# A change to a kernel

A Trainium2 kernel in raw Bass. Each change is traced through the code before it is run; then its result is given, and at the end why.

## The inputs

The reference program's inputs, by name, type and shape:

~~~text
L0_attn_x: float32 [16, 512, 128]
L0_attn_M_init: float32 [128, 128]
L0_attn_eta_w: float32 [128]
L0_attn_eta_b: float32 [1]
L0_attn_alpha_w: float32 [128]
L0_attn_alpha_b: float32 [1]
L0_attn_gate_w: float32 [128]
L0_attn_gate_b: float32 [1]
L0_attn_vg_w1: float32 [128, 128]
L0_attn_vg_w2: float32 [128, 128]
L0_ffn_Wq: float32 [128, 128]
L0_ffn_bq: float32 [128]
L0_ffn_Wk: float32 [128, 128]
L0_ffn_bk: float32 [128]
L0_ffn_Wv: float32 [128, 128]
L0_ffn_bv: float32 [128]
L0_ffn_Wo: float32 [128, 128]
L0_ffn_bo: float32 [128]
L0_ffn_router_w: float32 [128, 1]
L0_ffn_router_b: float32 [1]
L0_ffn_W1: float32 [4, 128, 512]
L0_ffn_b1: float32 [4, 512]
L0_ffn_W2: float32 [4, 512, 128]
L0_ffn_b2: float32 [4, 128]
L0_ffn_ln1_g: float32 [128]
L0_ffn_ln1_b: float32 [128]
L0_ffn_ln2_g: float32 [128]
L0_ffn_ln2_b: float32 [128]
~~~

## The kernel

This version passes the check below. Parts that the changes do not touch are left out, as marked.

~~~python
from collections import namedtuple
from contextlib import ExitStack
import concourse.bass as bass
from concourse import mybir
F32 = mybir.dt.float32
BF16 = mybir.dt.bfloat16
I32 = mybir.dt.int32
ACT = mybir.ActivationFunctionType
ALU = mybir.AluOpType
# ... lines 10 to 15 stand in the diff
Inputs = namedtuple("Inputs", _ATTN + _FFN)
def column(ap):
# ... lines 18 to 24 stand in the diff
    NCH = S // CH
    HALVES = P // CH
    TPB = S // P
    CW = CH + 1
    G = 2
    GB = B // G
    QUARTERS = 4
    STRIP = 32
    STRIPS = P // STRIP
    TQ = TILES // QUARTERS
    with ExitStack() as ctx:
        def sb(name, shape, dt=F32):
            return ctx.enter_context(nc.sbuf_tensor(name, shape, dt))
        def sem(name):
            return ctx.enter_context(nc.semaphore(name))
# ... lines 40 to 42 left out
        coef_keep = sb("coef_keep", [P, NCH, B])
        coef_err = sb("coef_err", [P, NCH, B])
        w1t = sb("w1t", [P, D])
        w2t = sb("w2t", [P, D])
        minit_t = sb("minit_t", [P, D])
        with ExitStack() as c2:
            def sb2(name, shape, dt=F32):
# ... lines 50 to 56 stand in the diff
            rstd = sb2("rstd", [P, TILES])
            neghalf = sb2("neghalf", [P, TILES])
            sumsq = sb2("sumsq", [P, 3, TILES])
            kinv = sb2("kinv", [P, TILES])
            halfmask = sb2("halfmask", [P, HALVES])
            key_w = sb2("key_w", [P, TILES, 2, HALVES])
            vecs = sb2("vecs", [P, 3])
            gate_rep = sb2("gate_rep", [P, P])
            token_rep = sb2("token_rep", [P, 2, STRIP])
            strips = sb2("strips", [P, STRIPS])
            select = sb2("select", [P, STRIPS, P])
            strip_bias = sb2("strip_bias", [P, 1])
            sig_sum = sb2("sig_sum", [P, B // 2, NCH])
            biases = sb2("biases", [P, 3])
            raw_w = sb2("raw_w", [P, 3, D])
            sig = sb2("sig", [P, B // 2, S])
            gate = sb2("gate", [P, B, NCH])
            alpha = sb2("alpha", [P, B, NCH])
            eta = sb2("eta", [P, B, NCH])
            ps_t = c2.enter_context(nc.psum_tensor("ps_t", [P, 2, S], F32))
            ps_g = c2.enter_context(nc.psum_tensor("ps_g", [P, 2, S], F32))
            ps_k = c2.enter_context(nc.psum_tensor("ps_k", [P, TILES, 2, HALVES], F32))
            ps_w = c2.enter_context(nc.psum_tensor("ps_w", [P, 4, P], F32))
            ps_b = c2.enter_context(nc.psum_tensor("ps_means", [P, STRIPS, B // 2, NCH], F32))
            x_in = [sem2(f"x_in{q}") for q in range(QUARTERS)]
            w_in = sem2("w_in")
            consts = sem2("consts")
# ... lines 84 to 106 left out
            block = c2.enter_context(nc.Block())
            x_rows = io.x.rearrange("b s d -> (b s) d").rearrange("(i p) d -> p i d", p=P)
# ... lines 109 to 112 left out
            def _(sp):
                for q in range(QUARTERS):
                    sp.dma_start(x_tok[:, quarter(q), :], x_rows[:, quarter(q), :]).then_inc(x_in[q], 16)
                later_loads(sp)
            @block.scalar
            def _(act):
                for n, w in enumerate((io.M_init, io.vg_w1, io.vg_w2)):
                    act.dma_start(raw_w[:, n, :], w).then_inc(w_in, 16)
                for n, (w, b) in enumerate(((io.eta_w, io.eta_b), (io.alpha_w, io.alpha_b), (io.gate_w, io.gate_b))):
                    act.dma_start(vecs[:, n:n + 1], column(w)).then_inc(w_in, 16)
                    act.dma_start(biases[:, n:n + 1], on_all(b, 1)).then_inc(w_in, 16)
                act.wait_ge(w_in, 16 * 9)
                for k in range(STRIPS):
                    strip = slice(k * STRIP, (k + 1) * STRIP)
                    act.activation(strip_bias[strip, :], biases[strip, k % 2:k % 2 + 1], ACT.Copy).then_inc(bias_done, 1)
                def spread(b, r):
                    act.wait_ge(t_done, b + 1)
                    at = slice(b, b + 1) if b.__class__ is int else bass.ds(b, 1)
                    act.activation(xhat[:, at, :, 0:CH], ps_t[:, r, :].rearrange("p (a c t) -> p a c t", a=1, t=CH),
                                   ACT.Copy).then_inc(xhat_done, 1)
# ... lines 133 to 151 left out
            def _(pool):
                pool.memset(ident[:], 0.0).then_inc(consts, 1)
                pool.memset(ones[:], 1.0).then_inc(consts, 1)
# ... lines 155 to 158 left out
                pool.affine_select(out=ident[:], in_=ident[:], compare_op=ALU.not_equal, fill=1.0, base=0,
# ... lines 160 to 169 left out
                for q in range(QUARTERS):
# ... lines 171 to 178 left out
                    pool.tensor_scalar(sumsq[:, 2, at], sumsq[:, 1, at], float(D), 1e-10, ALU.mult, ALU.max)\
                        .then_inc(sumsq_step, 1)
                    pool.wait_ge(sumsq_step, 3 * q + 3)
                    pool.tensor_tensor(kinv[:, at], sumsq[:, 2, at], neghalf[:, at], ALU.pow).then_inc(kinv_done, 1)
                    halves = halfmask[:].rearrange("p (a h) -> p a h", a=1).broadcast_to([P, TQ, HALVES])
                    pool.wait_ge(kinv_done, q + 1)
                    pool.tensor_tensor(key_w[:, at, 0, :], kinv[:, at].rearrange("p (i a) -> p i a", a=1)
# ... lines 186 to 191 stand in the diff
                    pe.wait_ge(key_w_done, 2 * (b * TPB // TQ) + 2)
                    for i in range(b * TPB, (b + 1) * TPB):
                        mm = pe.matmul(ps_k[:, i].rearrange("p k h -> p (k h)"), xn[:, i, :],
                                       key_w[:, i].rearrange("p k h -> p (k h)"), start=True, stop=True)
                    if b == B - 1:
                        mm.then_inc(key_mm, 1)
# ... lines 198 to 208 left out
                for b in range(B):
# ... lines 210 to 212 left out
                    for j in range(TPB):
                        mm = pe.transpose(ps_t[:, b % 2, j * P:(j + 1) * P], xn[:, b * TPB + j, :], ident[:])
                    mm.then_inc(t_done, 1)
                    if b == 0:
                        pe.wait_ge(w_in, 16 * 9)
                        for n in range(3):
                            mm = pe.transpose(ps_w[:, n, :], raw_w[:, n, :], ident[:])
# ... lines 220 to 235 left out
            def _(dve):
                def statistics(q):
                    dve.wait_ge(x_in[q], 16)
                    for i in range(q * TQ, (q + 1) * TQ):
                        dve.bn_stats(stats[:, i, :], x_tok[:, i, :]).then_inc(stat_done, 1)
# ... lines 241 to 246 left out
                def normalise(q):
                    dve.wait_ge(rstd_done, q + 1)
                    for i in range(q * TQ, (q + 1) * TQ):
                        ins = dve.tensor_scalar(xn[:, i, :], x_tok[:, i, :], meanvar[:, i, 0:1], rstd[:, i:i + 1],
# ... lines 251 to 254 left out
                for q in range(QUARTERS):
# ... lines 256 to 258 left out
                    if q == 0:
# ... lines 260 to 262 left out
                        dve.tensor_scalar(gate_rep[:], ones[:], vecs[:, 2:3], None, ALU.mult).then_inc(rep_done, 1)
                        for n in range(2):
                            dve.tensor_scalar(token_rep[:, n, :], ones[:, 0:STRIP], vecs[:, n:n + 1], None, ALU.mult)\
                               .then_inc(rep_done, 1)
                        for k in range(STRIPS):
                            dve.tensor_scalar(select[:, k, :], ones[:], strips[:, k:k + 1], None, ALU.mult)\
# ... lines 269 to 293 left out
        with ExitStack() as c3:
            def sb3(name, shape, dt=F32):
                return c3.enter_context(nc.sbuf_tensor(name, shape, dt))
            def sems(name):
                return [c3.enter_context(nc.semaphore(f"{name}{g}")) for g in range(G)]
            y = sb3("y", [P, G, GB, CH])
            hid = sb3("hid", [P, G, GB * CH])
            lead = sb3("lead", [P, G, GB])
            hsum = sb3("hsum", [P, G, GB])
            err = sb3("err", [P, G, GB])
            err_s = sb3("err_s", [P, G, GB])
            diag = sb3("diag", [P, G, GB, D])
            mta = sb3("mta", [P, B, D])
            sq = sb3("sq", [P, G, 2, D])
            ssq = sb3("ssq", [P, G, GB])
            norm2 = sb3("norm2", [P, G, GB])
            norm = sb3("norm", [P, G, GB])
            norm_inv = sb3("norm_inv", [P, G, GB])
            scale = sb3("scale", [P, G, GB])
            keep = sb3("keep", [P, G, GB])
            half = sb3("half", [P, GB])
            ps_y = [c3.enter_context(nc.psum_tensor(f"ps_y{g}", [P, 2, 512], F32)) for g in range(G)]
            ps_h = [c3.enter_context(nc.psum_tensor(f"ps_h{g}", [P, 512], F32)) for g in range(G)]
            ps_v = [c3.enter_context(nc.psum_tensor(f"ps_v{g}", [P, 512], F32)) for g in range(G)]
            start_done = c3.enter_context(nc.semaphore("start_done"))
# ... lines 319 to 323 left out
            norm_mm, norm_c, norm_done, ninv_a, ninv_b, scale_done = (
                sems(n) for n in ("norm_mm", "norm_c", "norm_done", "ninv_a", "ninv_b", "scale_done"))
            block = c3.enter_context(nc.Block())
# ... lines 327 to 334 left out
            def at(c):
                return slice(c, c + 1) if c.__class__ is int else bass.ds(c, 1)
            @block.tensor
            def _(pe):
# ... lines 339 to 342 left out
                def sums(g, c):
                    pe.wait_ge(hsum_done[g], c + 1)
                    pe.matmul(ps_h[g][:, 0:GB], w2t[:], hsum[:, g], start=True, stop=True).then_inc(hs_mm[g], 1)
                def body(c, first, last):
                    for g in range(G):
                        if not first:
                            pe.wait_ge(ssq_done[g], c * GB)
                            pe.matmul(ps_h[g][:, 0:GB], ones[:], ssq[:, g, :], start=True, stop=True).then_inc(norm_mm[g], 1)
                            if g == G - 1:
# ... lines 352 to 357 left out
                    for g in range(G):
                        pe.wait_ge(y_done[g], c + 1)
                        pe.matmul(ps_h[g][:], w1t[:], y[:, g].rearrange("p b t -> p (b t)"), start=True, stop=True)\
                          .then_inc(h_mm[g], 1)
                    if not last:
                        sums(0, c)
                    second(0, c + 1)
# ... lines 365 to 371 stand in the diff
                                mm = pe.matmul(ps_y[g][:, k, :], ones[:],
# ... lines 373 to 390 stand in the diff
                            act.wait_ge(v_mm[g], c)
                        act.activation(hid[:, g], ps_h[g][:], ACT.Silu).then_inc(h_done[g], 1)
                steps(nc.scalar, body)
            @block.gpsimd
            def _(pool):
                pool.memset(half[:], 0.5).then_inc(start_done, 1)
                def body(c, first, last):
                    if not first:
                        for g in range(G):
                            pool.wait_ge(norm_c[g], c)
                            pool.tensor_tensor(norm[:, g], norm2[:, g], half[:], ALU.pow).then_inc(norm_done[g], 1)
                    for g in range(G):
                        if last:
                            continue
                        if not first:
# ... lines 406 to 413 left out
                        pool.tensor_tensor(mta[:, g * GB:(g + 1) * GB, :], mt[:, g * GB:(g + 1) * GB, :],
                                           factor.rearrange("p (b a) -> p b a", a=1).broadcast_to([P, GB, D]),
# ... lines 416 to 419 left out
            def _(dve):
                dve.wait_ge(start_done, 1)
                dve.tensor_copy(mt[:], minit_t[:].rearrange("p (a d) -> p a d", a=1).broadcast_to([P, B, D]))\
                   .then_inc(start_done, 1)
                def outputs(g, c, done):
                    dve.wait_ge(v_mm[g], done)
                    dve.wait_ge(y_done[g], done)
                    dve.tensor_tensor(vg_t[:, g * GB:(g + 1) * GB, bass.ds(c * CH, CH)],
# ... lines 428 to 437 stand in the diff
                        if not first:
                            dve.wait_ge(norm_done[g], c)
                            dve.tensor_scalar(norm_inv[:, g], norm[:, g], 1e-6, None, ALU.add).then_inc(ninv_a[g], 1)
                            dve.wait_ge(ninv_a[g], c)
                            dve.reciprocal(norm_inv[:, g], norm_inv[:, g]).then_inc(ninv_b[g], 1)
                            dve.wait_ge(ninv_b[g], c)
# ... lines 444 to 448 left out
                        if first:
                            dve.tensor_copy(out_y, y_part(g, 0, CH)).then_inc(y_done[g], 1)
                            dve.tensor_copy(out_lead, y_part(g, CH, CW)).then_inc(lead_done[g], 1)
                        else:
                            if g == G - 1:
# ... lines 454 to 456 left out
                            dve.tensor_tensor(out_y, y_part(g, 0, CH), s.broadcast_to([P, 2, HB, CH]), ALU.mult)\
                               .then_inc(y_done[g], 1)
                            dve.tensor_tensor(out_lead, y_part(g, CH, CW), s, ALU.mult).then_inc(lead_done[g], 1)
                    def error(g):
                        dve.wait_ge(hs_mm[g], c + 1)
                        dve.wait_ge(lead_done[g], c + 1)
                        dve.scalar_tensor_tensor(out=err[:, g], in0=ps_h[g][:, 0:GB], scalar=1.0 / CH, in1=lead[:, g],
# ... lines 464 to 468 left out
                        dve.tensor_tensor(diag[:, g], ident[:].rearrange("p (a d) -> p a d", a=1).broadcast_to([P, GB, D]),
                                          err_s[:, g].rearrange("p (b a) -> p b a", a=1).broadcast_to([P, GB, D]),
                                          ALU.mult).then_inc(diag_done[g], 1)
                    def update(g):
                        dve.wait_ge(mta_done[g], c + 1)
                        if not first:
# ... lines 475 to 482 left out
                    if not last:
                        for g in range(G):
# ... lines 485 to 488 left out
                    outputs(0, c, c + 1)
                    if last:
                        outputs(1, c, c + 1)
                    else:
                        update(0)
                        update(1)
# ... lines 495 to 517 stand in the diff
            ("k", 15, 2), ("v", 17, 2), ("mx0", 19, 1), ("o0", 21, 0), ("o1", 23, 0), ("rk", 27, -1), ("o2", 29, 0))
    MIDDLE = 18
    LOOP_FROM, LOOP_TO = 2, 14
    FIRST, LAST = -2, B
    def valid(i, d):
        return 0 <= i + d < B
    def uses_before(i, name):
        order = [n for n, _, _ in MISC]
        if i.__class__ is int:
# ... lines 527 to 529 left out
    def used(i, name):
        if i.__class__ is int and not valid(i, [d for n, _, d in MISC if n == name][0]):
# ... lines 532 to 535 left out
    def wait(engine, semaphore, value):
        if value.__class__ is not int or value > 0:
            engine.wait_ge(semaphore, value)
# ... lines 539 to 546 left out
        for i in range(LOOP_TO, LAST + 1):
            body(i, i % 2)
    def on(i, d):
        return i.__class__ is not int or valid(i, d)
    sp_passed, pool_passed, _ = passed_by
    with ExitStack() as ctx:
        def sb(name, shape, dt=F32):
# ... lines 554 to 560 stand in the diff
        vareps = sb("vareps", [P, T])
        rstd = sb("rstd", [P, T])
        neghalf = sb("neghalf", [P, T])
        z = sb("z", [P, T, D])
        z_t = sb("z_t", [P, S])
# ... lines 566 to 578 stand in the diff
        attn = sb("attn", [P, T, H, HD])
        a_t = sb("a_t", [P, S])
        r_in = sb("r_in", [P, T, D])
        stats2 = sb("stats2", [P, T, 6])
        mv2 = sb("mv2", [P, T, 2])
        vareps2 = sb("vareps2", [P, T])
        rstd2 = sb("rstd2", [P, T])
# ... lines 586 to 592 left out
        lower = sb("lower", [P, P])
        place = sb("place", [P, T, E])
        pos_i = sb("pos_i", [P, T], I32)
        stacks = nc.dram_tensor("stacks", (2, 2, H, TERMS, HD, S), BF16, kind="Internal").ap()
        maxima = nc.dram_tensor("maxima", (2, 2, SHIFTS, PAIRS // 2 * T, P), BF16, kind="Internal").ap()
        ps_s = ctx.enter_context(nc.psum_tensor("ps_s", [P, 2, 2, S], F32))
        ps_x = ctx.enter_context(nc.psum_tensor("ps_x", [P, 2, S], F32))
# ... lines 600 to 606 stand in the diff
        stat_done = sem("stat_done")
        vareps_done = sem("vareps_done")
        mean_done = sem("mean_done")
        rstd_done = sem("rstd_done")
        z_done = sem("z_done")
        zb_done = sem("zb_done")
        split_step = sem("split_step")
# ... lines 614 to 637 left out
        kprod_done = sem("kprod_done")
        res_done = sem("res_done")
        keys_done = sem("keys_done")
        route_step = sem("route_step")
        hot_done = sem("hot_done")
        place_step = sem("place_step")
        pos_done = sem("pos_done")
# ... lines 645 to 651 stand in the diff
        def tokens(b):
            return slice(b * T, b * T + T) if b.__class__ is int else bass.ds(b * T, T)
        def tile_of(b, t):
            return slice(b * T + t, b * T + t + 1) if b.__class__ is int else bass.ds(b * T + t, 1)
        def seq(b):
            return slice(b, b + 1) if b.__class__ is int else bass.ds(b, 1)
        def by_tile(ap):
            return ap.rearrange("p (t d) -> p t d", d=D)
        def bcast_rows(ap):
# ... lines 661 to 673 stand in the diff
                        sp.dma_start(stacks[r, side, :, n, :, :], parts[:, order[n], side, :]).then_inc(spilled, 16)
            def stack(r, half, landed):
                pairs = slice(half * PAIRS // 2, (half + 1) * PAIRS // 2)
                rows = stacks.rearrange("r s (pr hh) n d t -> r s hh (n d) pr t", hh=2)
                both = stacks.rearrange("r s (pr hh) n d t -> r s (hh n d) pr t", hh=2)
                sp.dma_start(qs[r][0:PROWS, pairs, :], both[r, 0, :, pairs, :]).then_inc(landed, 16)
                for hh in range(2):
                    sp.dma_start(ks[r][:].rearrange("p (pr hh) t -> p pr hh t", hh=2)[HROWS * hh:HROWS * (hh + 1), pairs, hh, :],
                                 rows[r, 1, hh, :, pairs, :]).then_inc(landed, 16)
            def spill_maxima(half):
                own = PAIRS // 2 * T
                for hh in range(2):
                    sp.dma_start(maxima[half, hh].rearrange("n m t -> m n t"), mparts[own * hh:own * (hh + 1), half])\
                      .then_inc(mspilled[half], 16)
            def shift(b, r, half, landed):
                wait(sp, mspilled[half], 32 * (b + 1))
                sp.dma_start(qs[r][PROWS:KROWS, half * PAIRS // 2:(half + 1) * PAIRS // 2, :],
                             maxima[half].rearrange("hh n (pr q) t -> (hh n) pr (q t)", q=T)).then_inc(landed, 16)
# ... lines 692 to 708 left out
                if on(i, 2):
                    wait(sp, qk_mm, i * SLOTS + SLOTS // 2)
                    wait(sp, spilled, SPILLS * (i + 3))
                    stack(r, 0, st0_in)
            steps(nc.sync, body)
            sp.wait_ge(st0_in, STACKS * B)
# ... lines 715 to 720 stand in the diff
                wait(pe, misc_free, uses_before(i, name))
                tiles = [slice(t * P, (t + 1) * P) for t in range(T)]
                if name == "vg":
                    wait(pe, vg_copied, i + 3)
                    for t in tiles:
                        mm = pe.transpose(ps_m[:, t], vg_now[:, t], ident[:])
                elif name == "z":
                    wait(pe, z_done, T * (i + 3))
                    for n, t in enumerate(tiles):
                        mm = pe.transpose(ps_m[:, t], z[:, n, :], ident[:])
                elif name in "qkv":
                    if name == "v":
                        for t in tiles:
                            mm = pe.matmul(ps_m[:, t], z_t[:, t], wv[:], start=True, stop=True)
                    else:
                        mm = pe.matmul(ps_m[:], (wq if name == "q" else wk)[:], z_t[:], start=True, stop=True)
                elif name[:2] == "mx":
                    half = int(name[2])
                    wait(pe, max_done, UNITS * (i + 1) if half else UNITS * (i + 1) + UNITS // 2)
                    mm = pe.transpose(ps_m[0:H // 2 * T, 0:P], mx[:, half, :], ident[:])
                elif name[0] == "o":
                    g = int(name[1])
                    wait(pe, o_done, QUADS * (i - 1) + g + 1 if g == 3 else QUADS * i + g + 1)
                    for t in tiles:
                        mm = pe.transpose(ps_m[:, t], o_t[:, g % 2, t], ident[:])
                elif name == "at":
                    for n, t in enumerate(tiles):
                        mm = pe.transpose(ps_m[:, t], attn[:, n].rearrange("p h d -> p (h d)"), ident[:])
                elif name == "wo":
                    for t in tiles:
                        mm = pe.matmul(ps_m[:, t], a_t[:, t], wo[:], start=True, stop=True)
                elif name == "rk":
                    wait(pe, hot_done, i)
                    ahead = hot[:].rearrange("p t e -> p (t e)")
                    for k in range(T + 1):
                        mm = pe.matmul(ps_m[:, 0:(T + 1) * E], (ones if k else lower)[:],
                                       ahead[:, (T - k) * E:(2 * T + 1 - k) * E], start=(k == 0), stop=(k == T))
                mm.then_inc(misc_full, 1)
            def maxima_of(i, r, n):
                h, qt = n // T, n % T
                wait(pe, max_done, UNITS * (i + 1) + n - 1)
                pe.matmul(ps_x[:, n % 2, :], qs[1 - r][0:PROWS, h // 2, qt * P:(qt + 1) * P],
                          ks[1 - r][0:PROWS, h, :], start=True, stop=True).then_inc(mx_mm, 1)
            def values(b, r, v):
# ... lines 765 to 770 left out
                for j in range(4):
                    mm = pe.matmul(ps_o[32 * j:32 * j + VW, :], vaug[r][:, kt, 4 * g + j, :], prob[:, v % RING, j, :],
                                   start=(kt == 0), stop=(kt == T - 1))
                mm.then_inc(pv_mm, 1)
            def body(i, r):
                for s in range(SLOTS):
                    if on(i, 1):
                        if s == 0:
                            wait(pe, st0_in, STACKS * (i + 2))
                        if s == SLOTS // 2:
                            wait(pe, st1_in, STACKS * (i + 2))
                        maxima_of(i, r, 2 * s)
# ... lines 783 to 790 stand in the diff
                        wait(pe, exp_done, i * SLOTS + s - 1)
                        for hh in range(2):
                            mm = pe.matmul(ps_s[:, s % 2, hh, :], ks[r][0:KROWS, 2 * pair + hh, kt * P:(kt + 1) * P],
                                           qs[r][0:KROWS, pair, :], start=True, stop=True)
                        mm.then_inc(qk_mm, 1)
                    if on(i, 1):
# ... lines 797 to 807 left out
        def _(act):
            act.wait_ge(w_in, 16 * LOADS)
            def body(i, r):
                for s in range(SLOTS):
# ... lines 812 to 817 left out
                    if s == slot_of("z") and on(i, 2):
                        act.wait_ge(misc_full, used(i, "z"))
                        act.activation(z_t[:], ps_m[:], ACT.Copy).then_inc(misc_free, 1)
                    if s == slot_of("at") and on(i, -1):
                        act.wait_ge(misc_full, used(i, "at"))
                        act.activation(a_t[:], ps_m[:], ACT.Copy).then_inc(misc_free, 1)
                    for n, name in enumerate("qk"):
                        if s == slot_of(name) and on(i, 2):
# ... lines 826 to 828 left out
                            act.activation(qk[:, n, :], ps_m[:], ACT.Identity, bias=bqk[:, n:n + 1]).then_inc(qk_done, 1)
                            if n == 0:
                                wait(act, spilled, SPILLS * (i + 2))
                            act.activation(parts[:, 0, n, :], ps_m[:], ACT.Identity, bias=bqk[:, n:n + 1])\
# ... lines 833 to 836 left out
                    for g, at, d in ((3, 3, -1), (0, 11, 0), (1, 19, 0), (2, 27, 0)):
                        if s == at and on(i, d):
                            b = i + d
                            act.wait_ge(pv_mm, b * (SLOTS // 2) + 4 * g + 4)
                            wait(act, misc_full, (used(i - 1, "o2"), used(i, "o3"), used(i, "o0"), used(i - 1, "o1"))[g])
                            act.activation(o_t[:, g % 2, :], ps_o[:], ACT.Copy).then_inc(o_done, 1)
            steps(nc.scalar, body)
# ... lines 844 to 853 stand in the diff
                .then_inc(consts, 1)
            pool.iota(count[:], [[SEG, E]], base=0, channel_multiplier=0, allow_small_or_imprecise_dtypes=True)\
# ... lines 856 to 867 stand in the diff
            def body(i, r):
                if on(i, 2):
                    wait(pool, misc_full, used(i - 1, "vg"))
                    passed()
                    pool.tensor_copy(vg_now[:].rearrange("p (a s) -> p a s", a=1), vg_t[:, seq(i + 2), :]).then_inc(vg_copied, 1)
                if on(i, 1):
# ... lines 874 to 876 left out
                    pool.tensor_copy(vaug[1 - r][:, :, :, 0:HD],
                                     v_c[1 - r][:].rearrange("p t (h d) -> p t h d", d=HD)).then_inc(vaug_done, 1)
                if on(i, 2):
# ... lines 880 to 885 left out
                    pool.tensor_tensor(vg_t[:, seq(i + 2), :].rearrange("p a (t d) -> p (a t) d", d=D), z[:],
# ... lines 887 to 903 left out
                if on(i, -1):
                    wait(pool, scattered, 16 * T * (i - 1))
                    passed()
                    pool.tensor_copy(row[:, :, D:2 * D], x_tok[:, tokens(i - 1), :]).then_inc(res_done, 1)
# ... lines 908 to 919 left out
                    pool.tensor_scalar(number[:], number[:], float(S), 0.0, ALU.add, ALU.add).then_inc(x2_done, 1)
                if on(i, -1):
                    pool.wait_ge(pos_done, i)
                    pool.wait_ge(x2_done, i)
                    passed()
                    for t in range(T):
                        pool.indirect_dma_start(rows_dram, bass.IndirectOffsetOnAxis(ap=pos_i[:, t:t + 1], axis=0),
                                                row[:, t, :], None).then_inc(scattered, 16)
            steps(nc.gpsimd, body)
# ... lines 929 to 936 stand in the diff
                n = 2 * b + half
                rows = slice(0, H // 2 * T)
                dve.wait_ge(misc_full, use)
                wait(dve, (sh0_in, sh1_in)[half], SHIFTED * b)
                dve.tensor_copy(mparts[:, half, 0, :], ps_m[rows, 0:P]).then_inc(msplit_step, 1)
                dve.wait_ge(msplit_step, 3 * n + 1)
# ... lines 943 to 948 left out
            def normalise_quad(b, g, use):
                dve.wait_ge(misc_full, use)
                sums = ps_m[:].rearrange("p (t j c) -> p t j c", t=T, c=VW)
                dve.reciprocal(rden[:].rearrange("p t (j a) -> p t j a", a=1), sums[:, :, :, HD:HD + 1]).then_inc(rden_done, 1)
                dve.wait_ge(rden_done, QUADS * b + g + 1)
                dve.tensor_tensor(attn[:, :, 4 * g:4 * g + 4, :], sums[:, :, :, 0:HD],
                                  rden[:].rearrange("p t (j a) -> p t j a", a=1).broadcast_to([P, T, 4, HD]),
                                  ALU.mult).then_inc(misc_free, 1)
            def body(i, r):
                for s in range(SLOTS):
                    if s == 2 and on(i, 0):
                        split_maxima(i, 1, r, used(i, "mx1"))
                    if s == 4 and on(i, 2):
                        dve.wait_ge(misc_full, used(i, "vg"))
                        dve.tensor_tensor(x_tok[:, tokens(i + 2), :], x_tok[:, tokens(i + 2), :], by_tile(ps_m[:]), ALU.add)\
                           .then_inc(misc_free, 1)
                    if s == 5 and on(i, 2):
                        for t in range(T):
                            dve.bn_stats(stats[:, t, :], x_tok[:, tile_of(i + 2, t), :]).then_inc(stat_done, 1)
# ... lines 968 to 974 left out
                    if s in (8, 9) and on(i, 2):
# ... lines 976 to 979 left out
                        for t in range((s - 8) * T // 2, (s - 7) * T // 2):
                            dve.tensor_scalar(z[:, t:t + 1, :], x_tok[:, tile_of(i + 2, t), :], mv[:, t, 0:1], rstd[:, t:t + 1],
                                              ALU.subtract, ALU.mult).then_inc(z_done, 1)
                    if s == 12 and on(i, -1):
                        dve.wait_ge(misc_full, used(i, "wo"))
                        wait(dve, tnorm_done, T * (i - 1))
                        dve.tensor_tensor(r_in[:], vg_t[:, seq(i - 1), :].rearrange("p a (t d) -> p (a t) d", d=D),
                                          by_tile(ps_m[:]), ALU.add).then_inc(misc_free, 1)
                    if s == 13 and on(i, -1):
                        dve.wait_ge(misc_free, used(i, "wo"))
# ... lines 990 to 1014 left out
                    if s == 25 and on(i, -1):
# ... lines 1016 to 1019 left out
                        dve.tensor_scalar(route[:, 1, :], route[:, 0, :], router_b[:, 0:1], None, ALU.add)\
# ... lines 1021 to 1028 left out
                    if s == 26 and on(i, -1):
# ... lines 1030 to 1033 left out
                        dve.tensor_tensor(hot[:, T:2 * T, :], route_i[:, 2, :].rearrange("p (t a) -> p t a", a=1)
                                          .broadcast_to([P, T, E]), e_iota[:], ALU.is_equal).then_inc(hot_done, 1)
                    if s == 28 and on(i, -1):
# ... lines 1037 to 1039 left out
                        dve.tensor_tensor(place[:], ranks[:, 0:T, :], count[:].rearrange("p (a e) -> p a e", a=1)
                                          .broadcast_to([P, T, E]), ALU.add).then_inc(place_step, 1)
# ... lines 1042 to 1060 left out
                    if on(i, 1):
                        for n in (2 * s, 2 * s + 1):
                            h, qt = n // T, n % T
                            half = h // (H // 2)
                            col = (h % 2 * (PAIRS // 2) + h // 2 % (PAIRS // 2)) * T + qt
# ... lines 1066 to 1073 left out
def experts_program(nc, io, ident, rows_dram, seg, row_w, block_w, count, passed_by, out):
    B, S, D = io.x.shape
    E, _, F = io.W1.shape
    N = B * S
    NB = N // block_w + E - 1
    T = block_w // P
# ... lines 1080 to 1084 left out
    with ExitStack() as ctx:
        def sb(name, shape, dt=F32):
            return ctx.enter_context(nc.sbuf_tensor("e_" + name, shape, dt))
        def sem(name):
            return ctx.enter_context(nc.semaphore("e_" + name))
# ... lines 1090 to 1100 left out
        first = sb("first", [P, NB])
# ... lines 1102 to 1121 left out
        ps_a = ctx.enter_context(nc.psum_tensor("ps_a", [P, block_w], F32))
        ps_f = ctx.enter_context(nc.psum_tensor("ps_f", [P, FT, block_w], F32))
        ps_y = ctx.enter_context(nc.psum_tensor("ps_y", [P, block_w], F32))
        ps_b = ctx.enter_context(nc.psum_tensor("ps_b", [P, block_w], F32))
        consts = sem("consts")
        params_in = sem("params_in")
# ... lines 1128 to 1149 left out
        block = ctx.enter_context(nc.Block())
        def wait(engine, semaphore, value):
            if value.__class__ is not int or value > 0:
                engine.wait_ge(semaphore, value)
# ... lines 1154 to 1160 left out
        def bcast(ap):
            return ap.rearrange("p (a d) -> p a d", a=1).broadcast_to([P, T, D])
# ... lines 1163 to 1187 left out
        def _(sp):
            sp.dma_start(ln_gb[:, 0, :], on_all(io.ln2_g, D)).then_inc(params_in, 16)
            sp.dma_start(ln_gb[:, 1, :], on_all(io.ln2_b, D)).then_inc(params_in, 16)
            for e in range(E):
                sp.dma_start(biases_all[:, e, 0:FT], io.b1[e].rearrange("(f p) -> p f", p=P),
                             allow_slow_non_contiguous=True).then_inc(params_in, 16)
                sp.dma_start(biases_all[:, e, FT:FT + 1], column(io.b2[e])).then_inc(params_in, 16)
# ... lines 1195 to 1203 left out
            sp.wait_ge(params_in, 32 * (E + 1))
            sp.wait_ge(padded, 16 * (2 * E - 1))
            def body(j, r, before):
                at = slice(j, j + 1) if j.__class__ is int else bass.ds(j, 1)
# ... lines 1208 to 1216 left out
                sp.dma_start(w1[r][:], io.W1[one].rearrange("a p f -> p (a f)")).then_inc(weights_in[r], 16)
                sp.dma_start(w2[r][:], io.W2[one].rearrange("a (f p) d -> p (a f) d", p=P)).then_inc(weights_in[r], 16)
# ... lines 1219 to 1221 left out
        def _(pe):
            def turn(j, r, arrived):
                pe.wait_ge(rows_in[r], 16 * arrived)
                wait(pe, xt_done, j)
                for t in range(T):
                    mm = pe.transpose(ps_a[:, t * P:(t + 1) * P], rows[r][:, t, 0:D], ident[:])
# ... lines 1228 to 1234 left out
            def layer2(j, r, before):
                wait(pe, y_done, j)
                for f in range(FT):
                    if f == FT // 2 and (j.__class__ is not int or j < NB - 1):
# ... lines 1239 to 1242 left out
            def back(j, r):
                pe.wait_ge(y_done, j + 1)
                wait(pe, r_done, j)
                for t in range(T):
                    mm = pe.transpose(ps_b[:, t * P:(t + 1) * P], y_t[r][:, t * P:(t + 1) * P], ident[:])
                mm.then_inc(back_mm, 1)
            def body(j, r, before):
                layer1(j, r, before + 1)
                if j.__class__ is not int or j > 0:
# ... lines 1252 to 1257 left out
        def _(act):
            def inputs(j, r):
                act.wait_ge(xt_mm, j + 1)
                wait(act, hid_mm, (j - 1) * FT)
                act.activation(x_t[r][:], ps_a[:], ACT.Copy).then_inc(xt_done, 1)
# ... lines 1263 to 1272 left out
            def body(j, r, before):
                act.wait_ge(weights_in[r], 48 * (before + 1))
                middle(j, r)
                if j.__class__ is not int or j < NB - 1:
# ... lines 1277 to 1281 left out
        def _(dve):
# ... lines 1283 to 1296 left out
            chain(dve.tensor_tensor(passed_e[:], block_no[:].rearrange("p (n a) -> p n a", a=1).broadcast_to([P, NB, E]),
                                    ends[:].rearrange("p (a e) -> p a e", a=1).broadcast_to([P, NB, E]), ALU.is_ge))
            chain(dve.tensor_reduce(expert[:], passed_e[:], AX.X, ALU.add))
            chain(dve.tensor_tensor(passed_e[:], passed_e[:], n_blocks[:].rearrange("p (a e) -> p a e", a=1)
                                    .broadcast_to([P, NB, E]), ALU.mult))
            chain(dve.tensor_reduce(first[:], passed_e[:], AX.X, ALU.add))
            chain(dve.tensor_tensor(work[:, 0, :], block_no[:], first[:], ALU.subtract))
# ... lines 1304 to 1308 left out
            dve.wait_ge(params_in, 32 * (E + 1))
# ... lines 1310 to 1340 left out
def program(nc, io, out):
    B, S, D = io.x.shape
    E = io.W1.shape[0]
    TILES = B * S // P
    BLOCK_W = 512
    ROW_W = 2 * D + 4
    SEG = B * S + BLOCK_W
    with ExitStack() as ctx:
        ident = ctx.enter_context(nc.sbuf_tensor("ident", [P, P], F32))
        ones = ctx.enter_context(nc.sbuf_tensor("ones", [P, P], F32))
        count = ctx.enter_context(nc.sbuf_tensor("count", [P, E], F32))
        passed_by = [ctx.enter_context(nc.semaphore(f"{engine}_passed")) for engine in ("sp", "pool", "dve")]
        rows_dram = nc.dram_tensor("rows", (E * SEG + (E - 1) * BLOCK_W, ROW_W), F32, kind="Internal").ap()
        with ExitStack() as tokens:
            x_tok = tokens.enter_context(nc.sbuf_tensor("x_tok", [P, TILES, D], F32))
            vg_t = tokens.enter_context(nc.sbuf_tensor("vg_t", [P, B, S], F32))
            wq, wk, wv, wo = (tokens.enter_context(nc.sbuf_tensor(n, [P, D], F32)) for n in ("wq", "wk", "wv", "wo"))
# ... lines 1358 to 1363 stand in the diff
                sp.dma_start(bqk[:, 0:1], column(io.bq)).then_inc(params_in, 16)
                sp.dma_start(bqk[:, 1:2], column(io.bk)).then_inc(params_in, 16)
                for n, w in enumerate((io.bv, io.bo, io.ln1_g, io.ln1_b)):
# ... lines 1367 to 1375 stand in the diff
    import concourse.bacc as bacc
    from concourse.bass_utils import run_bass_kernel_spmd
    nc = bacc.Bacc("TRN2", target_bir_lowering=False, num_devices=1)
    arrays, aps = {}, []
    for name in ["L0_attn_" + n for n in _ATTN] + ["L0_ffn_" + n for n in _FFN]:
        a = np.ascontiguousarray(inputs[name])
# ... lines 1382 to 1386 left out
~~~

## The check

Each version is built for the chip and then run in the instruction-level simulator with its race detector on. The run must end, and the outputs must be finite and agree with the reference within bounds. A version can fail by a data race, a semaphore race, a deadlock, NaN or inf, wrong values, a read of memory that it has not written, or a refusal by the build. The simulator fills memory that was never written with NaN and refuses most reads of bytes that still belong to an earlier tile.

## Change 1, to the kernel above

~~~diff
--- before.py
+++ after.py
@@ -10,6 +10,10 @@
 AX = mybir.AxisListType
 P = 128
 EPS = 1e-5
+N_HEAD = 16
+SPLIT = 3
+PRODUCTS = 6
+VALUE_W = 32
 _ATTN = ("x", "M_init", "eta_w", "eta_b", "alpha_w", "alpha_b", "gate_w", "gate_b", "vg_w1", "vg_w2")
 _FFN = ("Wq", "bq", "Wk", "bk", "Wv", "bv", "Wo", "bo", "router_w", "router_b", "W1", "b1", "W2", "b2",
         "ln1_g", "ln1_b", "ln2_g", "ln2_b")
@@ -18,7 +22,7 @@
     return ap.rearrange("(p a) -> p a", a=1)
 def on_all(ap, n):
     return ap.rearrange("(a n) -> a n", a=1).broadcast_to([P, n])
-def memory_program(nc, io, x_tok, vg_t, ident, ones, later_loads):
+def memory_program(nc, io, x_tok, vg_t, ident, ones, later_loads, later_constants):
     B, S, D = io.x.shape
     TILES = B * S // P
     CH = 64
@@ -50,7 +54,7 @@
                 return c2.enter_context(nc.sbuf_tensor(name, shape, dt))
             def sem2(name):
                 return c2.enter_context(nc.semaphore(name))
-            xn = sb2("xn", [P, TILES, D])
+            xn = vg_t[:].rearrange("p b (j d) -> p (b j) d", d=D)
             stats = sb2("stats", [P, TILES, 6])
             meanvar = sb2("meanvar", [P, TILES, 2])
             vareps = sb2("vareps", [P, TILES])
@@ -186,6 +190,7 @@
                                        .broadcast_to([P, TQ, HALVES]), halves, ALU.mult).then_inc(key_w_done, 1)
                     pool.wait_ge(key_w_done, 2 * q + 1)
                     pool.tensor_tensor(key_w[:, at, 1, :], halves, key_w[:, at, 0, :], ALU.subtract).then_inc(key_w_done, 1)
+                later_constants(pool)
             @block.tensor
             def _(pe):
                 def mean_keys(b):
@@ -365,7 +370,6 @@
                     if last:
                         second(1, c + 1)
                     else:
-                        sums(1, c)
                         for g in range(G):
                             pe.wait_ge(diag_done[g], c + 1)
                             for k in range(2):
@@ -373,18 +377,26 @@
                                                diag[:, g, k * HB:(k + 1) * HB, :].rearrange("p b d -> p (b d)"),
                                                start=True, stop=True)
                                 mm.then_inc(spread_mm[g], 1)
+                                if g == 0 and k == 0:
+                                    sums(1, c)
                 steps(nc.tensor, body)
             @block.scalar
             def _(act):
+                def squared_norms(g, c):
+                    act.wait_ge(norm_mm[g], c)
+                    act.activation(norm2[:, g], ps_h[g][:, 0:GB], ACT.Copy).then_inc(norm_c[g], 1)
                 def body(c, first, last):
                     if not first:
                         for g in range(G):
                             for b in range(GB):
+                                if g == 1 and b == 3:
+                                    squared_norms(0, c)
                                 act.wait_ge(mt_done[g], c * GB + (b + 1 - GB))
                                 if b >= 2:
                                     act.wait_ge(ssq_done[g], c * GB + (b - 1 - GB))
                                 act.activation(sq[:, g, b % 2, :], mt[:, g * GB + b, :], ACT.Square,
                                                accum_out=ssq[:, g, b:b + 1]).then_inc(ssq_done[g], 1)
+                        squared_norms(1, c)
                     for g in range(G):
                         act.wait_ge(h_mm[g], c + 1)
                         if not first:
@@ -428,10 +440,6 @@
                                       ps_v[g][:].rearrange("p (b t) -> p b t", t=CH), y[:, g], ALU.add)\
                        .then_inc(v_done[g], 1)
                 def body(c, first, last):
-                    if not first:
-                        for g in range(G):
-                            dve.wait_ge(norm_mm[g], c)
-                            dve.tensor_copy(norm2[:, g], ps_h[g][:, 0:GB]).then_inc(norm_c[g], 1)
                     for g in range(G):
                         if not first and g == G - 1:
                             outputs(g, c - 1, c)
@@ -495,23 +503,23 @@
                 steps(nc.vector, body)
 def attention_program(nc, io, x_tok, vg_t, ident, ones, rows_dram, SEG, row_w, count, passed_by, loaded):
     B, S, D = io.x.shape
-    H = 16
+    H = N_HEAD
     HD = D // H
     SCALE = HD ** -0.5
     T = S // P
     PAIRS = H // 2
     LOADS = 12
     QUADS = H // 4
-    TERMS = 6
+    TERMS = PRODUCTS
     HROWS = TERMS * HD
     PROWS = 2 * HROWS
-    SHIFTS = 3
+    SHIFTS = SPLIT
     KROWS = PROWS + 2 * SHIFTS
     Q_PARTS = (0, 0, 1, 0, 1, 2)
     K_PARTS = (1, 0, 0, 2, 1, 0)
     SLOTS = 32
     UNITS = 64
-    VW = 32
+    VW = VALUE_W
     RING = 4
     E = io.W1.shape[0]
     MISC = (("mx1", 1, 0), ("vg", 3, 2), ("o3", 5, -1), ("at", 7, -1), ("z", 9, 2), ("wo", 11, -1), ("q", 13, 2),
@@ -554,7 +562,7 @@
             return ctx.enter_context(nc.sbuf_tensor("a_" + name, shape, dt))
         def sem(name):
             return ctx.enter_context(nc.semaphore("a_" + name))
-        wq, wk, wv, wo, bqk, rows_b, router_b, w_in = loaded
+        wq, wk, wv, wo, bqk, rows_b, router_b, w_in, ks, vaug, set_up = loaded
         vg_now = sb("vg_seq", [P, S])
         stats = sb("stats", [P, T, 6])
         mv = sb("mv", [P, T, 2])
@@ -566,13 +574,10 @@
         qk = sb("qk", [P, 2, S])
         parts = sb("parts", [P, 3, 2, S], BF16)
         qs = [sb(f"qs{r}", [P, PAIRS, S], BF16) for r in range(2)]
-        ks = [sb(f"ks{r}", [P, H, S], BF16) for r in range(2)]
         v_c = [sb(f"v_c{r}", [P, T, D]) for r in range(2)]
-        vaug = [sb(f"vaug{r}", [P, T, H, VW]) for r in range(2)]
         mx = sb("mx", [P, 2, H // 2 * T])
         mparts = sb("mparts", [H // 2 * T, 2, SHIFTS, P], BF16)
         mrest = sb("mrest", [H // 2 * T, P])
-        minus = sb("minus", [SHIFTS, S], BF16)
         prob = sb("prob", [P, RING, 4, S])
         o_t = sb("o_t", [P, 2, S])
         rden = sb("rden", [P, T, 4])
@@ -600,7 +605,6 @@
         ps_o = ctx.enter_context(nc.psum_tensor("ps_o", [P, S], F32))
         ps_m = ctx.enter_context(nc.psum_tensor("ps_m", [P, S], F32))
         consts = sem("consts")
-        kconst = sem("kconst")
         misc_full = sem("misc_full")
         misc_free = sem("misc_free")
         vg_copied = sem("vg_copied")
@@ -645,7 +649,7 @@
         scattered = sem("scattered")
         block = ctx.enter_context(nc.Block())
         bv, bo, ln_g, ln_b, rw = (rows_b[:, n, :] for n in range(5))
-        CONSTS = 14
+        CONSTS = 8
         STACKS = 3 * 16
         SHIFTED = 16
         SPILLS = 2 * TERMS * 16
@@ -661,13 +665,6 @@
             return ap.rearrange("p (a d) -> p a d", a=1).broadcast_to([P, T, D])
         @block.sync
         def _(sp):
-            sp.wait_ge(consts, CONSTS)
-            for r in range(2):
-                for hh in range(2):
-                    own = ks[r][:].rearrange("p (pr hh) t -> p pr hh t", hh=2)
-                    sp.dma_start(own[PROWS + SHIFTS * hh:PROWS + SHIFTS * (hh + 1), :, hh, :],
-                                 minus[:].rearrange("p (a t) -> p a t", a=1).broadcast_to([SHIFTS, PAIRS, S]))\
-                      .then_inc(kconst, 16)
             def spill(b, r):
                 for side, order in enumerate((Q_PARTS, K_PARTS)):
                     for n in range(TERMS):
@@ -715,6 +712,7 @@
             sp.wait_ge(st1_in, STACKS * B)
         @block.tensor
         def _(pe):
+            pe.wait_ge(set_up, 4 + 4 * 16)
             pe.wait_ge(w_in, 16 * LOADS)
             pe.wait_ge(consts, CONSTS)
             def misc(i, r, name):
@@ -783,8 +781,6 @@
                     if on(i, 0):
                         pair, kt = 2 * (s // 8) + s % 2, (s // 2) % T
                         if s == 0:
-                            if i.__class__ is int and i == 0:
-                                pe.wait_ge(kconst, 64)
                             wait(pe, sh0_in, SHIFTED * (i + 1))
                         if s == SLOTS // 2:
                             wait(pe, sh1_in, SHIFTED * (i + 1))
@@ -844,10 +840,7 @@
         @block.gpsimd
         def _(pool):
             pool.memset(neghalf[:], -0.5).then_inc(consts, 1)
-            pool.memset(minus[:], -1.0).then_inc(consts, 1)
             pool.memset(hot[:], 0.0).then_inc(consts, 1)
-            pool.memset(vaug[0][:], 0.0).then_inc(consts, 1)
-            pool.memset(vaug[1][:], 0.0).then_inc(consts, 1)
             pool.memset(lower[:], 1.0).then_inc(consts, 1)
             pool.memset(row[:], 0.0).then_inc(consts, 1)
             pool.iota(e_iota[:], [[0, T], [1, E]], base=0, channel_multiplier=0, allow_small_or_imprecise_dtypes=True)\
@@ -856,12 +849,9 @@
                 .then_inc(consts, 1)
             pool.iota(number[:], [[P, T]], base=0, channel_multiplier=1, allow_small_or_imprecise_dtypes=True)\
                 .then_inc(consts, 1)
-            pool.wait_ge(consts, 12)
+            pool.wait_ge(consts, 7)
             pool.affine_select(out=lower[:], in_=lower[:], compare_op=ALU.is_gt, fill=0.0, base=0,
                                pattern=[[1, P]], channel_multiplier=-1).then_inc(consts, 1)
-            for r in range(2):
-                last = pool.memset(vaug[r][:, :, :, HD:HD + 1], 1.0)
-            last.then_inc(consts, 1)
             pool.wait_ge(w_in, 16 * LOADS)
             def passed():
                 pool.sem_inc(pool_passed, 1)
@@ -929,8 +919,6 @@
             pool.wait_ge(scattered, 16 * T * B)
         @block.vector
         def _(dve):
-            for r in range(2):
-                dve.memset(ks[r][:].rearrange("p h t -> p (h t)").bitcast(F32), 0.0).then_inc(consts, 1)
             dve.wait_ge(w_in, 16 * LOADS)
             dve.wait_ge(consts, CONSTS)
             def split_maxima(b, half, r, use):
@@ -1358,6 +1346,21 @@
             bqk, rows_b, router_b = (tokens.enter_context(nc.sbuf_tensor(n, shape, F32))
                                      for n, shape in (("bqk", [P, 2]), ("rows_b", [P, 5, D]), ("router_b", [P, 1])))
             params_in = tokens.enter_context(nc.semaphore("params_in"))
+            heads, tiles, head_w = N_HEAD, S // P, D // N_HEAD
+            ks = [tokens.enter_context(nc.sbuf_tensor(f"ks{r}", [P, heads, S], BF16)) for r in range(2)]
+            vaug = [tokens.enter_context(nc.sbuf_tensor(f"vaug{r}", [P, tiles, heads, VALUE_W], F32)) for r in range(2)]
+            minus = tokens.enter_context(nc.sbuf_tensor("minus", [SPLIT, S], BF16))
+            set_up = tokens.enter_context(nc.semaphore("set_up"))
+            zeroed = tokens.enter_context(nc.semaphore("zeroed"))
+            def later_constants(pool):
+                pool.memset(minus[:], -1.0).then_inc(zeroed, 1)
+                for r in range(2):
+                    pool.memset(ks[r][:].rearrange("p h t -> p (h t)").bitcast(F32), 0.0).then_inc(zeroed, 1)
+                for r in range(2):
+                    pool.memset(vaug[r][:], 0.0).then_inc(set_up, 1)
+                pool.wait_ge(set_up, 2)
+                for r in range(2):
+                    pool.memset(vaug[r][:, :, :, head_w:head_w + 1], 1.0).then_inc(set_up, 1)
             def later_loads(sp):
                 for n, w in enumerate((io.Wq, io.Wk, io.Wv, io.Wo)):
                     sp.dma_start((wq, wk, wv, wo)[n][:], w).then_inc(params_in, 16)
@@ -1367,9 +1370,17 @@
                     sp.dma_start(rows_b[:, n, :], on_all(w, D)).then_inc(params_in, 16)
                 sp.dma_start(rows_b[:, 4, :], io.router_w.rearrange("d a -> a d").broadcast_to([P, D])).then_inc(params_in, 16)
                 sp.dma_start(router_b[:], on_all(io.router_b, 1)).then_inc(params_in, 16)
-            memory_program(nc, io, x_tok, vg_t, ident, ones, later_loads)
+                sp.wait_ge(zeroed, 3)
+                first = 2 * PRODUCTS * head_w
+                for r in range(2):
+                    for hh in range(2):
+                        own = ks[r][:].rearrange("p (pr hh) t -> p pr hh t", hh=2)
+                        sp.dma_start(own[first + SPLIT * hh:first + SPLIT * (hh + 1), :, hh, :],
+                                     minus[:].rearrange("p (a t) -> p a t", a=1).broadcast_to([SPLIT, heads // 2, S]))\
+                          .then_inc(set_up, 16)
+            memory_program(nc, io, x_tok, vg_t, ident, ones, later_loads, later_constants)
             attention_program(nc, io, x_tok, vg_t, ident, ones, rows_dram, SEG, ROW_W, count, passed_by,
-                              (wq, wk, wv, wo, bqk, rows_b, router_b, params_in))
+                              (wq, wk, wv, wo, bqk, rows_b, router_b, params_in, ks, vaug, set_up))
         experts_program(nc, io, ident, rows_dram, SEG, ROW_W, BLOCK_W, count, passed_by, out)
 def kernel(**inputs):
     import numpy as np
~~~

### Trace

**1. The diff, hunk by hunk.**
- Constants: N_HEAD=16, SPLIT=3, PRODUCTS=6, VALUE_W=32.
- `memory_program` takes `later_constants`. `xn` becomes a view of `vg_t`.
- Pool's memory block ends with `later_constants(pool)`.
- PE: `sums(1, c)` moves behind the first spread matmul of group 0 (bank `ps_h[1]`).
- ACT: `squared_norms` copies `ps_h[g]` to `norm2` and increments `norm_c[g]`. The DVE copy and its two `norm_mm` waits go.
- Attention: `ks`, `vaug`, `minus` and `kconst` leave. `set_up` arrives, CONSTS goes 14 to 8, and Pool's wait goes 12 to 7.
- `program`: `ks`, `vaug`, `minus`, `set_up`, `zeroed` and `later_constants` are added. `later_loads` gains a wait and four DMAs on `set_up`.

**2. Sizes.** `ps_y[g][:, k, :]` is 512 wide and takes HB·128 columns, so HB=4. `y` with GB·CH = 512 gives GB=8, so B=16. `ps_m` as one bank suggests S=512, which gives T=4 and TILES=64.

**3. The `xn` view.** In `p b (j d) -> p (b j) d`, the b stride is S and j covers S/D=4 blocks of D, so the merge is regular. `xn[:, i, :]` indexes tile i of 64, 32 KiB in all. Does anything write `vg_t` while `xn` is still read? The printed writer in the memory program is `outputs`, in the next block, after the transposes of `xn` that feed `ps_t`. No printed line in the first block uses `vg_t` otherwise. Attention then reads `vg_t` after all chunks were written.

**4. Space.** `ks` is 2×16 KiB, `vaug` is 2×8 KiB and `minus` 1 KiB: 49 KiB now live during the memory phase, less 32 KiB for `xn` in its first block. Lines 40 to 42 hide some buffers, so no total can be formed. In attention the sum is unchanged, since the same tensors have only moved outward.

**5. `sums(1, c)`.** PE now waits `diag_done[0] >= c + 1` before it runs `sums(1, c)`. Could DVE need `hs_mm[1]` before it gives `diag_done[0]`? `error(g)` waits `hs_mm[g]` of its own group and ends with that group's `diag`. `sums(0, c)` was issued earlier on PE, so `diag_done[0]` can come without `hs_mm[1]`. The calls sit in left-out lines 485 to 488. The printed body of `error` shows no cross-group wait. `sums` has its own scope and does not disturb `mm`. Its matmul still waits `hsum_done[1]`.

**6. `squared_norms`, first trip it runs (c=1).** ACT finishes the eight squares of group 0, so `ssq_done[0]` is 8. PE passes `pe.wait_ge(ssq_done[g], c * GB)` and issues the norm matmul, so `norm_mm[0]`=1. ACT at g=1, b=3 waits `norm_mm[0] >= 1`. PE is not waiting on ACT's group 1 before that matmul, so there is no cycle. After b=7 of group 1, `ssq_done[1]`=8, PE gives `norm_mm[1]`=1, and `squared_norms(1, 1)` passes. A middle trip c=4 uses 32 and 4 in the same way; the last trip still runs the code, because it is guarded only by `not first`.

**7. Is `ps_h[g]` overwritten before ACT has read it?** The next writer there is the h matmul, behind `y_done[g] >= c + 1`. DVE makes `y_done` after `norm_done[g] >= c`, Pool makes that after `norm_c[g] >= c`, and ACT makes that on completing the copy. The chain orders them. An ACT read of PSUM into SBUF is legal.

**8. Waits that DVE lost.** It lost `norm_mm[0]` and `norm_mm[1]`. The first returns through `norm_done[0]`. For the second, what does DVE write before `norm_done[1]`? It writes group 0's `norm_inv`, `scale`, `y` and `lead`, and `outputs(1, c - 1, c)`, which keeps its `v_mm` and `y_done` waits. Group 1's squares read `mt`, which the updates follow only after `norm_done[1]`. For `norm2`, Pool's read of trip c-1 precedes DVE's trip c-1 work, which leads to `mt_done`, which ACT awaited.

**9. CONSTS.** Remaining increments are neghalf, hot, lower and row (4), three iotas (7), and affine_select (8). The wait for 7 precedes the select, and 8 is the full count.

**10. `zeroed`.** Pool increments it for `minus` and for each `ks`: exactly 3. `sp.wait_ge(zeroed, 3)` takes all of them, so SP's DMAs read a finished `minus` and write `ks` rows 96 to 101 after the zeroing.

**11. `set_up`.** Pool writes `pool.memset(vaug[r][:], 0.0).then_inc(set_up, 1)` twice, then `pool.wait_ge(set_up, 2)`, then two memsets to 1.0 with one increment each. SP's four DMAs also carry `.then_inc(set_up, 16)`. The final PE wait of `4 + 4 * 16` = 68 takes every increment. Is the wait for 2 met only by Pool's own two?

**12.** SP is released by `zeroed`=3, reached when the second `ks` memset completes, before the `vaug` memsets need have completed. Nothing makes SP wait for `vaug`. Pool's wait for 2 is therefore concurrent with 64 counts from SP. On the DMA-engine page the Trainium skill states that an HWDGE issuer writes the counts of unused engines at once. Here the slowest dimension is SPLIT=3 on both sides, so k=3 and 13 counts may arrive immediately. The value 2 can thus be reached with no `vaug` memset finished.

**13. Consequence for `vaug`.** The 1.0 columns could start while the zero memset is still outstanding. Both memsets touch the same partitions on the same Q7 cores, and each core starts the next instruction after its own share, so the bytes probably still come out in order. The semaphore fault stands regardless of the values: one wait, two unordered sources.

**14. Remaining places.** PE, the attention reader of `ks` and `vaug`, waits for 68 before any matmul. Stack DMAs write `ks` rows 0 to 95, disjoint from the shift rows, and SP itself passed `zeroed`. The last use of `kconst` is gone. `head_w`=8 selects the same column HD as before.

**15. Weighing.** The rest closes as far as the printed lines show it. The mixed `set_up` semaphore is present on every schedule and arises in the first block. A check of semaphore ordering should report it before any value is compared. The forecast is a semaphore race at `pool.wait_ge(set_up, 2)`.

Verdict before the run: it fails with a semaphore race (chance of passing: 5 in 100).

### Result

The version failed with a semaphore race.

~~~text
SemaphoreRace: Pool (I-255) waits for semaphore $104 set_up >= 2, which can be met by Pool (I-252) (incremented it to 1), Pool (I-253) (incremented it to 2) and also by SP (I-72) (incremented it to 66): on hardware the wait may pass after either.
~~~

## Trying a fix

Steps 11 and 12 found it: I-252 and I-253 are the two `vaug` zero memsets, and I-72 is an SP constant DMA. Moving the memsets to `zeroed`, with Pool and SP both waiting for its total of 5, leaves `set_up` 66 counts, all awaited by PE.

~~~diff
--- before.py
+++ after.py
@@ -713,5 +713,5 @@
         @block.tensor
         def _(pe):
-            pe.wait_ge(set_up, 4 + 4 * 16)
+            pe.wait_ge(set_up, 2 + 4 * 16)
             pe.wait_ge(w_in, 16 * LOADS)
             pe.wait_ge(consts, CONSTS)
@@ -1358,6 +1358,6 @@
                     pool.memset(ks[r][:].rearrange("p h t -> p (h t)").bitcast(F32), 0.0).then_inc(zeroed, 1)
                 for r in range(2):
-                    pool.memset(vaug[r][:], 0.0).then_inc(set_up, 1)
-                pool.wait_ge(set_up, 2)
+                    pool.memset(vaug[r][:], 0.0).then_inc(zeroed, 1)
+                pool.wait_ge(zeroed, 5)
                 for r in range(2):
                     pool.memset(vaug[r][:, :, :, head_w:head_w + 1], 1.0).then_inc(set_up, 1)
@@ -1371,5 +1371,5 @@
                 sp.dma_start(rows_b[:, 4, :], io.router_w.rearrange("d a -> a d").broadcast_to([P, D])).then_inc(params_in, 16)
                 sp.dma_start(router_b[:], on_all(io.router_b, 1)).then_inc(params_in, 16)
-                sp.wait_ge(zeroed, 3)
+                sp.wait_ge(zeroed, 5)
                 first = 2 * PRODUCTS * head_w
                 for r in range(2):
~~~

Only Pool increments `zeroed`: one for `minus`, two for `ks`, two for `vaug`. Both waits take all five, so no uncounted increment remains. `set_up` receives two from the ones memsets and 64 from SP, and its only wait is for 66. No space is added, and Pool never waits for the DMAs behind SP's wait, so no cycle forms. The remaining risk is a fault in the left-out lines around `xn` or the norms that the first message hid. Chance of passing: 87 in 100.

The patched version passed the check.

The run confirms that `set_up` without an intermediate wait ends the race, and it showed no further fault; the patched version was not run on a chip. The patch cures the fault but adds more order than needed. SP's DMAs read `minus` and write `ks`, yet `sp.wait_ge(zeroed, 5)` also holds them for the two `vaug` memsets, whose bytes they do not touch. Whether SP could have kept its wait for 3 was not tested by this run.

## Why change 1 failed

The rule is the message's: a wait that unordered increments can also meet is a race. An uncounted increment that can stand in for a counted one is safe only when it is ordered after the wait or after the increments that the wait counted; SP's were ordered after neither.

The passing kernel's `pool.wait_ge(consts, 12)` needed all 12 increments that can come before it (ten Pool, two DVE; the other two of the 14 follow it on Pool), and the DMAs counted on `kconst`.

On a chip the wait could pass early: the Trainium skill's DMA page says an HWDGE issuer writes unused engines' counts at once. Harm is unclear. Both memsets start at partition 0, so the same cores write the same bytes, and the skill calls each Q7 strict FIFO. Not run.

The trace in hindsight. Steps 11 and 12 decided it, and they hold. The recounts hold too: CONSTS is 4 + 3 + 1 = 8, the failing version's total on PE is 4 + 64 = 68, the shift rows are 96 to 101, and the moved tensors come to 32 + 16 + 1 = 49 KiB. The message settles that the mixed wait is refused whatever the bytes hold; step 13's "probably still come out in order" stays open for the chip. Step 5 rested on left-out lines around the `error` calls, and step 4 formed no total; the patched version keeps both places unchanged and shows that the check accepts them.

To carry over. When set-up work moves and its counters are merged, list every engine and DMA that increments the semaphore of each intermediate wait. A wait below the full count needs the other increments that can stand in for a counted one ordered after it or after those it counts; otherwise one cure is to give the counted work a semaphore that the other source does not increment, as the patched version's `vaug` zero memsets have in `zeroed`.
